# A change to a kernel

A Trainium2 kernel in Tile for eight cores. Each change is traced through the code before it is run; then its result is given, and at the end why.

## The inputs

From the reference program:

~~~python
kernel_name = 'mk_flamingo_gated_d1_seqx_r4_ab5aec'
~~~

The reference program's inputs, by name, type and shape, before any split over the cores:

~~~text
x: bfloat16 [4, 512, 512]
ctx_2048: bfloat16 [4, 1024, 512]
g_xattn: bfloat16 [1]
g_ffn: bfloat16 [1]
L0_xattn_wq: bfloat16 [512, 512]
L0_xattn_bq: bfloat16 [512]
L0_xattn_wkv: bfloat16 [1024, 512]
L0_xattn_bkv: bfloat16 [1024]
L0_xattn_wp: bfloat16 [512, 512]
L0_xattn_bp: bfloat16 [512]
L0_ffn_gate_w: bfloat16 [512, 1536]
L0_ffn_up_w: bfloat16 [512, 1536]
L0_ffn_down_w: bfloat16 [1536, 512]
L0_ffn_gate_scale: bfloat16 [1536]
L0_ffn_up_scale: bfloat16 [1536]
L0_ffn_down_scale: bfloat16 [512]
~~~

## The kernel

This version passes the check below.

~~~python
from contextlib import ExitStack
import concourse.bass as bass
from concourse import mybir
from concourse.libnrt import PhysicalAddress, get_dma_mask_from_physical
from concourse.masks import make_identity
from concourse.replica_groups import logical_to_physical_core_id
FP = mybir.dt.float32
BF = mybir.dt.bfloat16
U16 = mybir.dt.uint16
I32 = mybir.dt.int32
ACT = mybir.ActivationFunctionType
ALU = mybir.AluOpType
AX = mybir.AxisListType
PSUM = bass.MemoryType.PSUM
SUM_LO, SUM_HI = 1e-20, 1e25
MAGIC = 12582912.0
SCALE = 1.0 / (32.0 ** 0.5)
ALL8 = ("core_a", "core_b", "hbm")
BATCH = ("core_a", "core_b")
def input_shard_spec():
    return {
        "x": (BATCH, "hbm", None),
        "ctx_2048": (BATCH, "hbm", None),
        "L0_xattn_wq": ("hbm", None),
        "L0_xattn_bq": ("hbm",),
        "L0_xattn_wp": (ALL8, None),
        "L0_ffn_gate_w": (BATCH, "hbm"),
        "L0_ffn_up_w": (BATCH, "hbm"),
        "L0_ffn_down_w": (None, ALL8),
        "L0_ffn_gate_scale": ("hbm",),
        "L0_ffn_up_scale": ("hbm",),
        "L0_ffn_down_scale": (ALL8,),
    }
def _phys(arm, r):
    return logical_to_physical_core_id(arm.logical - arm.logical % 8 + r, arm.node_id_4)
def _target(arm, r):
    ph = _phys(arm, r)
    pa = PhysicalAddress.from_phys(ph, node_id=arm.node_id_4)
    return dict(
        pid=pa.pnc,
        routing_id=pa.rid,
        dma_engine_mask=get_dma_mask_from_physical(arm.pa.phys, ph),
    )
def _count(arm, src, dst):
    return bin(get_dma_mask_from_physical(_phys(arm, src), _phys(arm, dst))).count("1")
def kernel(tc, ins, outs):
    nc = tc.nc
    out = outs[0]
    V, S, G, T = nc.vector, nc.scalar, nc.gpsimd, nc.tensor
    POOL = mybir.EngineType.Pool
    with ExitStack() as st:
        sb = st.enter_context(tc.tile_pool(name="sb", bufs=1))
        wk = st.enter_context(tc.tile_pool(name="wk", bufs=2))
        pp = st.enter_context(tc.tile_pool(name="pp", bufs=4))
        ps = st.enter_context(tc.tile_pool(name="ps", bufs=1, space=PSUM))
        def s_tile():
            return ps.tile([128, 2, 512], FP, tag="s", bufs=2, name="s")
        def b_tile(dt=FP):
            return ps.tile([128, 512] if dt == FP else [128, 1024], dt, tag="b", bufs=3, name="b")
        ctx_sb = sb.tile([128, 4, 512], BF, name="ctx_sb")
        cv = ins["ctx_2048"].rearrange("a (t p) c -> p (a t) c", p=128)
        x_sb = sb.tile([128, 2, 512], BF, name="x_sb")
        xv = ins["x"].rearrange("a (t p) c -> p (a t) c", p=128)
        wq_sb = sb.tile([128, 2, 512], BF, name="wq_sb")
        wkv_sb = sb.tile([128, 4, 512], BF, name="wkv_sb", tag="wkv_sb")
        S.dma_start(out=ctx_sb[:, 0:2], in_=cv[:, 0:2])
        nc.sync.dma_start(out=x_sb[:, 0], in_=xv[:, 0])
        wqv = ins["L0_xattn_wq"].rearrange("(t p) c -> p t c", p=128)
        nc.sync.dma_start(out=wq_sb[:, 0], in_=wqv[:, 0])
        S.dma_start(out=ctx_sb[:, 2:4], in_=cv[:, 2:4])
        spid = nc.sync.partition_id()
        h256 = (spid % 2) * 256
        wkv = ins["L0_xattn_wkv"]
        bkv = ins["L0_xattn_bkv"]
        bk_sb = sb.tile([128, 2], BF, name="bk_sb")
        bq_sb = sb.tile([128, 2], BF, name="bq_sb")
        bv_b = sb.tile([128, 256], BF, name="bv_b")
        bp_b = sb.tile([128, 512], BF, name="bp_b")
        g_b = sb.tile([128, 2], BF, name="g_b")
        wp_sb = sb.tile([64, 512], BF, name="wp_sb")
        gud = sb.tile([128, 2304], BF, name="gud")
        sc_b = sb.tile([128, 1600], BF, name="sc_b")
        nc.sync.dma_start(out=wkv_sb[:, 0:2], in_=wkv[bass.ds(h256, 256), :].rearrange("(t p) c -> p t c", p=128))
        nc.sync.dma_start(out=bk_sb[:], in_=bkv[bass.ds(h256, 256)].rearrange("(t p) -> p t", p=128))
        nc.sync.dma_start(out=bq_sb[:], in_=ins["L0_xattn_bq"].rearrange("(t p) -> p t", p=128))
        nc.sync.dma_start(out=wq_sb[:, 1], in_=wqv[:, 1])
        nc.sync.dma_start(out=wkv_sb[:, 2:4], in_=wkv[bass.ds(h256 + 512, 256), :].rearrange("(t p) c -> p t c", p=128))
        nc.sync.dma_start(out=x_sb[:, 1], in_=xv[:, 1])
        nc.sync.dma_start(out=gud[:, 0:768], in_=ins["L0_ffn_gate_w"][:, :])
        nc.sync.dma_start(out=gud[:, 768:1536], in_=ins["L0_ffn_up_w"][:, :])
        nc.sync.dma_start(out=sc_b[:, 0:768], in_=ins["L0_ffn_gate_scale"][:].partition_broadcast(128))
        nc.sync.dma_start(out=sc_b[:, 768:1536], in_=ins["L0_ffn_up_scale"][:].partition_broadcast(128))
        nc.sync.dma_start(out=wp_sb[:], in_=ins["L0_xattn_wp"][:, :])
        nc.sync.dma_start(out=gud[:, 1536:2304].rearrange("p (c o) -> p c o", c=12),
                          in_=ins["L0_ffn_down_w"].rearrange("(c p) o -> p c o", p=128))
        nc.sync.dma_start(out=sc_b[:, 1536:1600], in_=ins["L0_ffn_down_scale"][:].partition_broadcast(128))
        nc.sync.dma_start(out=g_b[:, 1:2], in_=ins["g_ffn"][:].partition_broadcast(128))
        nc.sync.dma_start(out=g_b[:, 0:1], in_=ins["g_xattn"][:].partition_broadcast(128))
        nc.sync.dma_start(out=bv_b[:], in_=bkv[bass.ds(h256 + 512, 256)].partition_broadcast(128))
        nc.sync.dma_start(out=bp_b[:], in_=ins["L0_xattn_bp"][:].partition_broadcast(128))
        ms = tc.manual_schedule(engines={mybir.EngineType.PE, mybir.EngineType.Activation, mybir.EngineType.DVE, mybir.EngineType.Pool})
        ms.__enter__()
        junk = sb.tile([128, 512], BF, name="junk")
        V.memset(junk[:], 1.0)
        warm = sb.tile([128, 1], FP, name="warm")
        V.memset(warm[:], 0.0)
        S.activation(warm[:], warm[:], ACT.Tanh)
        ident = sb.tile([128, 128], BF, name="ident")
        make_identity(nc, ident[:])
        ones = sb.tile([128, 1], BF, name="ones")
        V.memset(ones[:], 1.0)
        magic = sb.tile([128, 1], FP, name="magic")
        V.memset(magic[:], MAGIC)
        onef = sb.tile([128, 1], FP, name="onef")
        V.memset(onef[:], 1.0)
        mhalf = sb.tile([128, 1], FP, name="mhalf")
        V.memset(mhalf[:], -0.5)
        tg = sb.tile([128, 2], FP, name="tg")
        bkf = sb.tile([128, 2], FP, name="bkf")
        bqf = sb.tile([128, 2], FP, name="bqf")
        ctxS = sb.tile([128, 4, 512], BF, name="ctxS")
        ctxR = sb.tile([128, 4, 512], BF, name="ctxR")
        xT = [sb.tile([128, 4, 128], BF, name=f"xT{t}") for t in range(2)]
        xR = [sb.tile([128, 4, 128], BF, name=f"xR{t}") for t in range(2)]
        payp = sb.tile([128, 4, 64], BF, name="payp")
        payg = sb.tile([128, 1536], BF, name="payg")
        payd = sb.tile([128, 12, 64], BF, name="payd")
        allp = sb.tile([128, 8, 256], BF, name="allp")
        allg = sb.tile([128, 8, 1536], BF, name="allg")
        alld = sb.tile([128, 8, 768], BF, name="alld")
        oS = [sb.tile([128, 256], BF, name=f"oS{t}") for t in range(2)]
        og = [sb.tile([128, 512], BF, name=f"og{t}") for t in range(2)]
        oR = [o[:, 256:512] for o in og]
        fin = [sb.tile([128, 512], BF, name=f"fin{t}") for t in range(2)]
        land0 = sb.tile([128, 8, 512], BF, name="land0")
        land1 = [sb.tile([128, 8, 256], BF, name=f"land1{t}") for t in range(2)]
        oS2 = [sb.tile([128, 256], BF, name=f"oS2{t}") for t in range(2)]
        og2 = [sb.tile([128, 512], BF, name=f"og2{t}") for t in range(2)]
        oR2 = [o[:, 256:512] for o in og2]
        fin2 = [sb.tile([128, 512], BF, name=f"fin2{t}") for t in range(2)]
        land2 = [sb.tile([128, 8, 512], BF, name=f"land2{t}") for t in range(2)]
        bad1 = sb.tile([1, 16], FP, name="bad1")
        bad8 = sb.tile([1, 8, 16], FP, name="bad8")
        cc = st.enter_context(tc.collective(
            replica_groups=[list(range(8))],
            shared_outs=[ctxR[:], xR[0][:], xR[1][:], allp[:], allg[:], alld[:], oR[0], oR[1],
                         land0[:], land1[0][:], land1[1][:],
                         bad8[:], oR2[0], oR2[1], land2[0][:], land2[1][:]],
            sems=16,
        ))
        s_c, s_x0, s_x1, s_wp, s_wg, s_wd, s_o0, s_o1, s_f0, s_f1, s_f2, s_bad, s_p0, s_p1, s_g0, s_g1 = cc.sems
        def pair_send(dst, src, sem):
            for arm in tc.SwitchCoreId([POOL]):
                me = arm.logical % 8
                cc.remote_dma(dst, src, remote_sem=sem, **_target(arm, me ^ 1))
                cc.wait_inc(sem, _count(arm, me ^ 1, me), acquire=[dst])
        def transpose4(dst, src_blocks, copier):
            n = src_blocks[0].shape[0]
            p = b_tile(BF)
            for k in range(4):
                T.transpose(p[:, k * n:(k + 1) * n], src_blocks[k], ident[:n, :n])
            copier(dst, p[:, 0:4 * n].rearrange("p (k n) -> p k n", k=4))
        def vcopy(o, i):
            V.tensor_copy(o, i)
        def acopy(o, i):
            S.activation(o, i, ACT.Copy)
        def ctx_tile(t):
            transpose4(ctxS[:, :, t * 128:(t + 1) * 128], [ctx_sb[:, t, k * 128:(k + 1) * 128] for k in range(4)], acopy)
        def ln_stats(src, tag):
            stt = wk.tile([128, 6], FP, name=f"st{tag}", tag="bnst")
            V.bn_stats(stt[:], src)
            return ln_rstd(stt[:], tag)
        def ln_rstd(stt, tag):
            mv = sb.tile([128, 2], FP, name=f"mv{tag}")
            V.bn_aggr(mv[:], stt)
            ve = sb.tile([128, 1], FP, name=f"ve{tag}")
            V.tensor_scalar(ve[:], mv[:, 1:2], 1e-5, None, op0=ALU.add)
            rstd = sb.tile([128, 1], FP, name=f"rstd{tag}")
            G.tensor_tensor(rstd[:], ve[:], mhalf[:], op=ALU.pow)
            return mv[:, 0:1], rstd
        def quant(dst, src, scl, sx, first=None, rest=None):
            rest = rest or V
            n, w = src.shape[0], src.shape[1]
            a = wk.tile([128, 512], FP, name="qa", tag="qa")
            if first is S:
                S.activation(a[:n, :w], src, ACT.Identity, bias=magic[:n], scale=scl)
            else:
                V.tensor_scalar(a[:n, :w], src, scl, MAGIC, op0=ALU.mult, op1=ALU.add)
            b = wk.tile([128, 512], FP, name="qb", tag="qb")
            rest.tensor_scalar(b[:n, :w], a[:n, :w], MAGIC + 127.0, MAGIC - 127.0, op0=ALU.min, op1=ALU.max)
            if sx is None:
                rest.tensor_scalar(dst, b[:n, :w], MAGIC, None, op0=ALU.subtract)
            else:
                rest.tensor_scalar(dst, b[:n, :w], MAGIC, sx, op0=ALU.subtract, op1=ALU.mult)
        xst = {}
        def x_stats(t):
            mean, rstd = ln_stats(x_sb[:, t], f"x{t}")
            xc = wk.tile([128, 512], FP, name="xc", tag="xc")
            V.tensor_scalar(xc[:], x_sb[:, t], mean, None, op0=ALU.subtract)
            am = sb.tile([128, 1], FP, name=f"am{t}")
            V.tensor_reduce(am[:], xc[:], axis=AX.X, op=ALU.max, apply_absolute_value=True)
            xst[t] = rstd, xc, am
        def x_quant(t):
            rstd, xc, am = xst[t]
            sx = sb.tile([128, 1], FP, name=f"sx{t}")
            V.tensor_scalar(sx[:], am[:], rstd[:], 1.0 / 127.0, op0=ALU.mult, op1=ALU.mult)
            V.tensor_scalar(sx[:], sx[:], 1e-8, None, op0=ALU.max)
            iv = sb.tile([128, 1], FP, name=f"iv{t}")
            V.reciprocal(iv[:], sx[:])
            V.tensor_scalar(iv[:], iv[:], rstd[:], None, op0=ALU.mult)
            xd = wk.tile([128, 512], BF, name="xd", tag="xd")
            quant(xd[:], xc[:], iv[:], sx[:])
            xst[t] = xd
        def x_out(t):
            transpose4(xT[t][:], [xst[t][:, k * 128:(k + 1) * 128] for k in range(4)], vcopy)
            pair_send(xR[t][:], xT[t][:], (s_x0, s_x1)[t])
        wqT = sb.tile([128, 4, 256], BF, name="wqT")
        wqs, wqi, wqd = [], [], []
        def wq_stats(j):
            am = sb.tile([128, 1], FP, name=f"wam{j}")
            V.tensor_reduce(am[:], wq_sb[:, j], axis=AX.X, op=ALU.max, apply_absolute_value=True)
            sw = sb.tile([128, 1], FP, name=f"wqs{j}")
            V.tensor_scalar(sw[:], am[:], 1.0 / 127.0, 1e-8, op0=ALU.mult, op1=ALU.max)
            iv = sb.tile([128, 1], FP, name=f"wiv{j}")
            V.reciprocal(iv[:], sw[:])
            wqs.append(sw)
            wqi.append(iv)
        def wq_quant(j, rest):
            wd = sb.tile([128, 512], BF, name=f"wd{j}")
            quant(wd[:], wq_sb[:, j], wqi[j][:], None, S if j == 0 else V, rest)
            wqd.append(wd)
        def wq_out(j):
            transpose4(wqT[:, :, j * 128:(j + 1) * 128], [wqd[j][:, k * 128:(k + 1) * 128] for k in range(4)], vcopy)
        wkvT = sb.tile([128, 4, 512], BF, name="wkvT")
        def wkv_tile(t, copier):
            transpose4(wkvT[:, :, t * 128:(t + 1) * 128], [wkv_sb[:, t, k * 128:(k + 1) * 128] for k in range(4)], copier)
        kT = [sb.tile([128, 1024], BF, name=f"kT{j}") for j in range(2)]
        qT = [sb.tile([128, 4, 128], BF, name=f"qT{j}") for j in range(2)]
        vS = sb.tile([128, 8, 8, 33], BF, name="vS")
        G.memset(vS[:, :, :, 32:33], 1.0)
        def ctx_rhs(half, k):
            return (ctxS, ctxR)[half][:, k, :]
        def k_proj(j, half, act):
            p = b_tile()
            for k in range(4):
                T.matmul(p[:], wkvT[:, k, j * 128:(j + 1) * 128], ctx_rhs(half, k), start=(k == 0), stop=(k == 3))
            o = kT[j][:, half * 512:(half + 1) * 512]
            if act:
                S.activation(o, p[:], ACT.Identity, bias=bkf[:, j:j + 1])
            else:
                V.tensor_scalar(o, p[:], bkf[:, j:j + 1], None, op0=ALU.add)
        def q_proj(j, slot):
            src = (xT[0], xR[0], xR[1], xT[1])[slot]
            p = b_tile()
            for k in range(4):
                T.matmul(p[:, 0:128], wqT[:, k, j * 128:(j + 1) * 128], src[:, k, :], start=(k == 0), stop=(k == 3))
            V.tensor_scalar(qT[j][:, slot, :], p[:, 0:128], wqs[j][:], bqf[:, j:j + 1], op0=ALU.mult, op1=ALU.add)
        def v_proj(kp, act):
            p = b_tile()
            for i in range(2):
                half, kk = kp // 2, (kp % 2) * 2 + i
                for k in range(4):
                    T.matmul(p[:, i * 256:(i + 1) * 256], ctx_rhs(half, k)[:, kk * 128:(kk + 1) * 128], wkvT[:, k, 256:512],
                             start=(k == 0), stop=(k == 3))
            o = vS[:, 2 * kp:2 * kp + 2, :, 0:32]
            i = p[:].rearrange("p (c h d) -> p c h d", c=2, h=8)
            if act:
                S.activation(o, i, ACT.Copy)
            else:
                V.tensor_copy(o, i)
        eb = sb.tile([128, 2304], U16, name="eb")
        em = eb[:].bitcast(BF)
        def prep_exp(lo, hi):
            V.tensor_scalar(eb[:, lo:hi], gud[:, lo:hi].bitcast(U16), 0x7F80, None, op0=ALU.bitwise_and)
            V.tensor_scalar(em[:, lo:hi], em[:, lo:hi], 2.0 ** -6, 1.5 * 2.0 ** 20, op0=ALU.max, op1=ALU.mult)
        def round_e4m3(E, lo, hi):
            t1 = wk.tile([128, 768], FP, name="t1", tag="t1")
            E.tensor_tensor(t1[:], gud[:, lo:hi], em[:, lo:hi], op=ALU.add)
            t2 = wk.tile([128, 768], FP, name="t2", tag="t2")
            E.tensor_tensor(t2[:], t1[:], em[:, lo:hi], op=ALU.subtract)
            return t2
        def bcast(dst, src, sem):
            inc = cc.remote_dma_broadcast_einops(dst[:], src, remote_sem=sem, repeat="R p f -> S p R f")
            cc.wait_inc(sem, inc, acquire=[dst[:]])
        def prep_half(E, lo):
            t2 = round_e4m3(E, lo, lo + 768)
            E.tensor_tensor(payg[:, lo:lo + 768], t2[:], sc_b[:, lo:lo + 768], op=ALU.mult)
        def prep_down():
            t2 = round_e4m3(G, 1536, 2304)
            ds2 = sb.tile([128, 64], FP, name="ds2")
            V.tensor_scalar(ds2[:], sc_b[:, 1536:1600], tg[:, 1:2], 0.5, op0=ALU.mult, op1=ALU.mult)
            G.tensor_tensor(payd[:], t2[:].rearrange("p (k i) -> p k i", k=12),
                            ds2[:].unsqueeze(1).broadcast_to([128, 12, 64]), op=ALU.mult)
        def wp_quant():
            am = sb.tile([64, 1], FP, name="wpam")
            V.tensor_reduce(am[:], wp_sb[:], axis=AX.X, op=ALU.max, apply_absolute_value=True)
            sw = sb.tile([64, 1], FP, name="wps")
            V.tensor_scalar(sw[:], am[:], 1.0 / 127.0, 1e-8, op0=ALU.mult, op1=ALU.max)
            iv = sb.tile([64, 1], FP, name="wpiv")
            V.reciprocal(iv[:], sw[:])
            wd = sb.tile([64, 512], BF, name="wpd", tag="wd0")
            quant(wd[:], wp_sb[:], iv[:], sw[:])
            xst["wp"] = wd
        def wp_out():
            transpose4(payp[:], [xst["wp"][:, k * 128:(k + 1) * 128] for k in range(4)], vcopy)
            bcast(allp, payp[:].rearrange("p k n -> p (k n)"), s_wp)
        def gate_w(k, c, base):
            o = base + (c % 6) * 128
            return allg[:, 2 * k + c // 6, o:o + 128]
        def down_w(c, r0, r1):
            return alld[:, r0:r1, c * 64:(c + 1) * 64]
        tiles = [(sl, hp, half) for sl in range(4) for half in range(2) for hp in range(4)]
        s_of, p_of, o_of = {}, {}, {}
        def qk(n):
            sl, hp, half = tiles[n]
            j, r0 = hp // 2, (hp % 2) * 64
            s = s_tile()
            for kk in range(4):
                for hh in range(2):
                    r = r0 + 32 * hh
                    T.matmul(s[:, hh, kk * 128:(kk + 1) * 128],
                             kT[j][r:r + 32, half * 512 + kk * 128: half * 512 + (kk + 1) * 128],
                             qT[j][r:r + 32, sl, :], start=True, stop=True, tile_position=(r, 0))
            s_of[n] = s
        def ex(n):
            p = pp.tile([128, 2, 512], BF, name="p", tag="p")
            S.activation(p[:], s_of.pop(n)[:], ACT.Exp, scale=SCALE)
            p_of[n] = p
        def o_tile():
            return ps.tile([128, 512], FP, tag="o", bufs=1, name="o")
        def o_view(t):
            return t[:, 0:264].rearrange("p (h d) -> p h d", h=8)
        def dummy(t, cols, start=False):
            w = 512 if start else 128
            for _ in range(cols // w):
                T.matmul(t[:, 512 - w:512], junk[:, 0:128], junk[:, 0:w], start=start, stop=True, skip_group_check=True)
        def scale_rows(dst, op, rc):
            t = wk.tile([128, 256], FP, name="on", tag="on")
            V.tensor_tensor(t[:].rearrange("p (h d) -> p h d", h=8), op[:, :, 0:32],
                            rc.unsqueeze(2).broadcast_to([128, 8, 32]), op=ALU.mult)
            V.tensor_tensor(dst, t[:], bv_b[:], op=ALU.add)
        def pv(n):
            sl, hp, half = tiles[n]
            if n % 8 == 0:
                o_of[sl] = o_tile()
            op, p = o_view(o_of[sl]), p_of.pop(n)
            for hh in range(2):
                for kk in range(4):
                    hd = hp * 2 + hh
                    T.matmul(op[:, hd, :], p[:, hh, kk * 128:(kk + 1) * 128], vS[:, half * 4 + kk, hd, :],
                             start=(n % 8 == 0 and hh == 0 and kk == 0), stop=(half == 1 and kk == 3), skip_group_check=True)
        sums = sb.tile([128, 4, 8], FP, name="sums")
        def bad_rows():
            ok = sb.tile([128, 32], FP, name="ok")
            fl = sums[:].rearrange("p s h -> p (s h)")
            V.tensor_scalar(ok[:], fl, SUM_LO, None, op0=ALU.is_ge)
            V.scalar_tensor_tensor(ok[:], fl, SUM_HI, ok[:], op0=ALU.is_le, op1=ALU.mult)
            okm = sb.tile([128, 1], FP, name="okm")
            V.tensor_reduce(okm[:], ok[:], axis=AX.X, op=ALU.min)
            bad = sb.tile([128, 1], BF, name="bad")
            V.tensor_scalar(bad[:], okm[:], -1.0, 1.0, op0=ALU.mult, op1=ALU.add)
            V.memset(bad1[:], 0.0)
            return bad
        def bad_send(bad):
            pc = o_tile()
            T.matmul(pc[0:1, 0:1], bad[:], ones[:], start=True, stop=True)
            V.tensor_copy(bad1[:, 0:1], pc[0:1, 0:1])
            inc = cc.remote_dma_broadcast_einops(bad8[:], bad1[:], remote_sem=s_bad, repeat="R p f -> S p R f")
            cc.wait_inc(s_bad, inc, acquire=[bad8[:]])
        def bad_sum():
            nbad = sb.tile([1, 1], I32, name="nbad")
            tot = sb.tile([1, 1], FP, name="tot")
            V.tensor_reduce(tot[:], bad8[:], axis=AX.XY, op=ALU.add)
            V.tensor_copy(nbad[:], tot[:])
            return nbad
        ocs = {}
        def norm_copy(sl):
            oc = ocs[sl] = wk.tile([128, 8, 33], FP, name="oc", tag="oc")
            V.tensor_copy(oc[:], o_view(o_of[sl]))
        def norm(sl, dst):
            oc = ocs[sl]
            rc = wk.tile([128, 8], FP, name="rc", tag="rc")
            V.reciprocal(rc[:], oc[:, :, 32])
            scale_rows(dst, oc, rc[:])
            V.tensor_copy(sums[:, sl, :], oc[:, :, 32])
        def norm_last(sl, dst):
            op = o_view(o_of[sl])
            rc = wk.tile([128, 8], FP, name="rc", tag="rc")
            V.reciprocal(rc[:], op[:, :, 32])
            scale_rows(dst, op, rc[:])
            S.activation(sums[:, sl, :], op[:, :, 32], ACT.Copy)
        wr = {}
        mode = {"late": False, "tail": False, "hold": False, "go": False}
        def wp_rel():
            wpr = wr[0] = sb.tile([128, 4, 512], BF, name="wpr", tag="wkv_sb")
            hh = (wr["pid"] % 2) * 128
            src = allp
            for i in range(2):
                for e in range(2):
                    off = (hh + e * 64) if i == 0 else (128 - hh + e * 64)
                    G.tensor_copy(wpr[:, 2 * i + e, :].rearrange("p (r o) -> p r o", r=8), src[:, :, bass.ds(off, 64)])
        def block(t, og, dst, v=""):
            am2 = sb.tile([128, 2], FP, name=f"oam2{v or t}")
            for i in ((0, 1) if t == 0 else (1, 0)):
                V.tensor_reduce(am2[:, i:i + 1], og[:, i * 256:(i + 1) * 256], axis=AX.X, op=ALU.max, apply_absolute_value=True)
                yield 0
            so = sb.tile([128, 1], FP, name=f"so{v or t}")
            V.tensor_tensor(so[:], am2[:, 0:1], am2[:, 1:2], op=ALU.max)
            V.tensor_scalar(so[:], so[:], 1.0 / 127.0, 1e-8, op0=ALU.mult, op1=ALU.max)
            iv = sb.tile([128, 1], FP, name=f"oiv{v or t}")
            V.reciprocal(iv[:], so[:])
            yield 0
            oq = wk.tile([128, 512], BF, name="oq", tag="xd")
            quant(oq[:], og[:], iv[:], None)
            V.tensor_scalar(so[:], so[:], tg[:, 0:1], None, op0=ALU.mult)
            yield 0
            yield 0
            oT = sb.tile([128, 4, 128], BF, name=f"oT{v or t}", tag=f"oT{0 if v else t}")
            transpose4(oT[:], [oq[:, k * 128:(k + 1) * 128] for k in range(4)], vcopy)
            yield 512
            yield 0
            nh = 2 if t else 1
            cw = [slice(h * 512 // nh, (h + 1) * 512 // nh) for h in range(nh)]
            x1 = sb.tile([128, 512], FP, name=f"x1{v or t}", tag=f"x1{0 if v else t}")
            stt = wk.tile([128, 2, 6], FP, name=f"stx{v or t}", tag="bnst2")
            pr = [b_tile() for _ in cw]
            for h, cols in enumerate(cw):
                for k in range(4):
                    T.matmul(pr[h][:, cols], oT[:, k, :], wr[0][:, k, cols], start=(k == 0), stop=(k == 3))
            for h, cols in enumerate(cw):
                V.scalar_tensor_tensor(x1[:, cols], pr[h][:, cols], so[:], xb[t][:, cols], op0=ALU.mult, op1=ALU.add)
            yield 2048
            for h, cols in enumerate(cw):
                V.bn_stats(stt[:, h, :], x1[:, cols])
            mean, rstd = ln_rstd(stt[:, 0:nh, :], f"f{v or t}")
            yield 0
            xn = wk.tile([128, 512], BF, name="xn", tag="xd")
            V.tensor_scalar(xn[:], x1[:], mean, rstd[:], op0=ALU.subtract, op1=ALU.mult)
            yield 0
            xnT = sb.tile([128, 4, 128], BF, name=f"xnT{v or t}", tag=f"xnT{0 if v else t}")
            transpose4(xnT[:], [xn[:, k * 128:(k + 1) * 128] for k in range(4)], vcopy)
            yield 512
            yield 0
            fu = sb.tile([128, 12, 128], BF, name=f"fu{v or t}", tag=f"fu{0 if v else t}")
            for g in range(3):
                at = 3 if t == 0 and g == 0 else 1
                if mode["late"]:
                    s = ps.tile([128, 512], FP, tag="s", bufs=2, name="sg")
                    pw = (s[:], b_tile()[:])
                else:
                    pw = (b_tile()[:], b_tile()[:])
                for w, base in ((0, 0), (1, 768)):
                    for c4 in range(4):
                        for k in range(4):
                            T.matmul(pw[w][:, c4 * 128:(c4 + 1) * 128], gate_w(k, g * 4 + c4, base), xnT[:, k, :],
                                     start=(k == 0), stop=(k == 3))
                        if c4 == at and w == 1 and mode["late"] and t == 0:
                            th = pp.tile([128, 512], FP, name="th", tag="p")
                            S.activation(th[:], pw[0], ACT.Tanh, scale=0.5)
                            tt = wk.tile([128, 512], FP, name="tt", tag="t2")
                            if g == 2:
                                V.scalar_tensor_tensor(tt[:], th[:], 1.0, pw[0], op0=ALU.add, op1=ALU.mult)
                                yield 512
                                continue
                            gs = pp.tile([128, 512], FP, name="gs", tag="p")
                            S.activation(gs[:], pw[0], ACT.Copy)
                            S.activation(th[:], th[:], ACT.Identity, bias=onef[:])
                            G.tensor_tensor(tt[:], th[:], gs[:], op=ALU.mult)
                        elif c4 == at and w == 1:
                            th = wk.tile([128, 512], FP, name="th", tag="qa")
                            S.activation(th[:], pw[0], ACT.Tanh, scale=0.5)
                            tt = wk.tile([128, 512], FP, name="tt", tag="qb")
                            V.scalar_tensor_tensor(tt[:], th[:], 1.0, pw[0], op0=ALU.add, op1=ALU.mult)
                        if c4 == 3 and w == 1 and mode["late"] and t == 0:
                            us = wk.tile([128, 512], FP, name="us", tag="t1")
                            S.activation(us[:], pw[1], ACT.Copy)
                            G.tensor_tensor(fu[:, g * 4:(g + 1) * 4, :].rearrange("p c n -> p (c n)"), us[:], tt[:], op=ALU.mult)
                        elif c4 == 3 and w == 1:
                            V.tensor_tensor(fu[:, g * 4:(g + 1) * 4, :].rearrange("p c n -> p (c n)"), pw[1], tt[:], op=ALU.mult)
                        yield 512
            yield -1
            ph = [b_tile() for _ in range(nh)]
            for c0, c1 in (((0, 8), (8, 12)) if t else ((0, 12),)):
                for h in range(nh):
                    cols = slice(h * 512 // nh, (h + 1) * 512 // nh)
                    for c in range(c0, c1):
                        T.matmul(ph[h][:, cols], fu[:, c, :], down_w(c, h * 8 // nh, (h + 1) * 8 // nh), start=(c == 0), stop=(c == 11))
                        if c < 11:
                            yield 512 // nh
                    if c1 == 12:
                        V.tensor_tensor(dst[:, cols], ph[h][:, cols], x1[:, cols], op=ALU.add)
                        yield 1
        def final_send(land, src, sem):
            for arm in tc.SwitchCoreId([POOL]):
                me = arm.logical % 8
                cc.remote_dma(land[:, me, :], src, remote_sem=sem, **_target(arm, 0))
                if me == 0:
                    cc.wait_inc(sem, sum(_count(arm, r, 0) for r in range(8)), acquire=[land[:]])
        def store(land, t, cols):
            with tc.If(spid == 0):
                nc.sync.dma_start(out=out.rearrange("b n c -> (b n) c").rearrange("(r q p) c -> q p r c", r=8, q=2)[t][:, :, cols],
                                  in_=land[:])
        own0, own1 = og[0][:, 0:256], og[1][:, 0:256]
        xb = []
        def run(gens, budget):
            done = 0
            while gens and done < budget and not (mode["tail"] and mode["hold"]):
                c = next(gens[0], None)
                if c is None:
                    gens.pop(0)
                elif c == 0:
                    break
                elif c < 0:
                    mode["hold"] = mode["tail"] and not mode["go"]
                else:
                    done += c
            return done
        wt = o_tile()
        dummy(wt, 3072, True)
        ctx_tile(0)
        ctx_tile(1)
        x_stats(0)
        wq_stats(0)
        dummy(wt, 512, True)
        ctx_tile(2)
        ctx_tile(3)
        pair_send(ctxR[:], ctxS[:], s_c)
        x_quant(0)
        V.tensor_copy(bkf[:], bk_sb[:])
        V.tensor_copy(bqf[:], bq_sb[:])
        dummy(wt, 1024, True)
        wkv_tile(0, acopy)
        wq_quant(0, V)
        k_proj(0, 0, True)
        wkv_tile(1, acopy)
        x_out(0)
        wq_out(0)
        wkv_tile(2, acopy)
        wkv_tile(3, acopy)
        k_proj(1, 0, True)
        wq_stats(1)
        wq_quant(1, V)
        dummy(wt, 1024, True)
        q_proj(0, 0)
        wq_out(1)
        qk(0)
        qk(1)
        prep_exp(0, 768)
        prep_half(G, 0)
        def late_consts():
            for t in range(2):
                b = sb.tile([128, 512], FP, name=f"xb{t}")
                V.scalar_tensor_tensor(b[:], bp_b[:], tg[:, 0:1], x_sb[:, t], op0=ALU.mult, op1=ALU.add)
                xb.append(b)
        def first(n):
            if n == 0:
                v_proj(0, False)
                prep_exp(768, 1536)
                x_stats(1)
                prep_half(G, 768)
            elif n == 1:
                k_proj(1, 1, True)
                v_proj(1, False)
                x_quant(1)
            elif n == 2:
                S.activation(tg[:], g_b[:], ACT.Tanh)
                v_proj(2, False)
            elif n == 3:
                v_proj(3, False)
                x_out(1)
                bcast(allg, payg[:], s_wg)
            elif n == 4:
                q_proj(0, 1)
                q_proj(1, 1)
                prep_exp(1536, 2304)
                return 1024
            elif n == 5:
                wp_quant()
                prep_down()
            elif n == 8:
                wp_out()
                wr["pid"] = G.partition_id()
                bcast(alld, payd[:].rearrange("p k i -> p (k i)"), s_wd)
                late_consts()
                return 256
            elif n in (11, 12):
                for j in range(2):
                    q_proj(j, n - 9)
                return 1024
            return 0 if n > 4 else 2048
        gens = []
        blk1 = block(1, og[1], fin[1])
        for n in range(34):
            if n < 32:
                ex(n)
            if n == 0:
                k_proj(0, 1, True)
                q_proj(1, 0)
            if n + 2 < 32:
                qk(n + 2)
            m = n - 2
            done = first(n)
            if m >= 0:
                pv(m)
                if m == 16:
                    gens.append(block(0, og[0], fin[0]))
                if m == 23:
                    norm_copy(2)
                if m == 29:
                    mode["late"] = True
                if m not in (29, 30):
                    done += run(gens, 1024 - done)
                if m in (29, 30):
                    pass
                elif m == 23:
                    dummy(b_tile(), 1024 - done, True)
                else:
                    dummy(o_of[tiles[m][0]], (1024 if m % 8 == 7 or m in (24, 25) else 768 if m > 25 else 512) - done)
                if m in (7, 15):
                    norm_copy(m // 8)
                if m == 7:
                    norm(0, own0)
                if m == 15:
                    norm(1, oS[0][:])
                    pair_send(oR[0], oS[0][:], s_o0)
                    wp_rel()
                if m == 25:
                    norm(2, oS[1][:])
                    pair_send(oR[1], oS[1][:], s_o1)
                if m == 29:
                    next(blk1)
        norm_last(3, own1)
        mode["tail"] = True
        wt = o_tile()
        run(gens, 2560)
        budgets = [2560, 1024, 512, 0, 1536, 2560, 2560, 1024]
        sent, bad = 0, None
        while True:
            c = next(blk1, None)
            if c is None:
                break
            if c == 0 and budgets:
                if len(budgets) == 3:
                    mode["hold"], mode["go"] = False, True
                want = budgets.pop(0)
                got = run(gens, want)
                if got < want and len(budgets) < 4:
                    dummy(wt, min(1024, want - got), True)
            if not gens and not sent:
                sent = 1
                final_send(land0, fin[0][:], s_f0)
            if len(budgets) == 3 and bad is None:
                bad = bad_rows()
            if len(budgets) == 2 and bad is not True:
                bad_send(bad)
                bad = True
                wt = o_tile()
            if c == 1:
                if sent == 1:
                    final_send(land1[0], fin[1][:, 0:256], s_f1)
                else:
                    final_send(land1[1], fin[1][:, 256:512], s_f2)
                sent += 1
        nbad = bad_sum()
        store(land0, 0, slice(0, 512))
        store(land1[0], 1, slice(0, 256))
        store(land1[1], 1, slice(256, 512))
        ms.__exit__(None, None, None)
        def exact(sl, dst):
            op = o_view(o_tile())
            for hd in range(8):
                j, r = hd // 4, (hd % 4) * 32
                s = s_tile()
                for half in range(2):
                    T.matmul(s[:, half, :], qT[j][r:r + 32, sl, :], kT[j][r:r + 32, half * 512:(half + 1) * 512],
                             start=True, stop=True, tile_position=(r, 0))
                mx = wk.tile([128, 1], FP, name="mx", tag="mx")
                V.tensor_reduce(mx[:], s[:], axis=AX.XY, op=ALU.max)
                V.tensor_scalar(mx[:], mx[:], -SCALE, None, op0=ALU.mult)
                p = pp.tile([128, 2, 512], BF, name="p", tag="p")
                S.activation(p[:], s[:], ACT.Exp, bias=mx[:], scale=SCALE)
                tp = b_tile(BF)
                for kc in range(8):
                    T.transpose(tp[:, kc * 128:(kc + 1) * 128], p[:, kc // 4, (kc % 4) * 128:(kc % 4 + 1) * 128], ident[:])
                pT = pp.tile([128, 8, 128], BF, name="pT", tag="p")
                V.tensor_copy(pT[:].rearrange("p k q -> p (k q)"), tp[:])
                for kc in range(8):
                    T.matmul(op[:, hd, :], pT[:, kc, :], vS[:, kc, hd, :], start=(kc == 0 and hd == 0), stop=(kc == 7),
                             skip_group_check=True)
            rc = wk.tile([128, 8], FP, name="rc", tag="rc")
            V.reciprocal(rc[:], op[:, :, 32])
            scale_rows(dst, op, rc[:])
        flag = nc.values_load(nbad[0:1, 0:1], min_val=0, max_val=1024)
        with tc.If(flag > 0):
            exact(1, oS2[0][:])
            pair_send(oR2[0], oS2[0][:], s_p0)
            exact(2, oS2[1][:])
            pair_send(oR2[1], oS2[1][:], s_p1)
            exact(0, og2[0][:, 0:256])
            exact(3, og2[1][:, 0:256])
            for t, sem in ((0, s_g0), (1, s_g1)):
                for _ in block(t, og2[t], fin2[t], "x"):
                    pass
                final_send(land2[t], fin2[t][:], sem)
                store(land2[t], t, slice(0, 512))
~~~

## The check

Each version is built for the chip and then run in the instruction-level simulator with its race detector on. The run must end, and the outputs must be finite and agree with the reference within bounds. A version can fail by a data race, a semaphore race, a deadlock, NaN or inf, wrong values, a read of memory that it has not written, or a refusal by the build. The simulator fills memory that was never written with NaN and refuses most reads of bytes that still belong to an earlier tile. Tile gives a tile its slot at its first write; tiles of one tag take their slots in the order in which the code first writes them, while other ready work may be reordered; a deadlock over slots is found when the kernel is built.

## Change 1, to the kernel above

~~~diff
--- before.py
+++ after.py
@@ -633,7 +633,7 @@
         mode["tail"] = True
         wt = o_tile()
         run(gens, 2560)
-        budgets = [2560, 1024, 512, 0, 1536, 2560, 2560, 1024]
+        budgets = [2560, 1024, 512, 0, 1024, 2560, 3072, 2048]
         sent, bad = 0, None
         while True:
             c = next(blk1, None)
~~~

### Trace

1. The one hunk rewrites `budgets`: entry 5 goes 1536→1024, entry 7 goes 2560→3072, entry 8 goes 1024→2048. No buffer, shape or semaphore is named. What moves is where block 0's generator is resumed between block 1's steps, so tags `b` (3 banks), `s`, `o` (1 bank), `t1`, `t2`, and the filler `dummy(wt, ...)` are touched.

2. State on entry. Block 0 joins `gens` at m=16. It gives 0 at m=16..20, 512 then 0 at m=21, 2048 at m=22, 0 at m=23 and 24, and 512 then 0 at m=25. Gate/up group g=0 then takes two 512 steps at each of m=26, 27, 28 and 31 (29 and 30 skip `run`). The tail's `run(gens, 2560)` does five steps of g=1. Left over: three steps of g=1, eight of g=2, the `-1`, then 12 down matmuls giving eleven 512s and a 1.

3. Block 1 gave its first 0 at m=29. Eight zeros remain, one per budget entry. Entries 1 to 4 (2560, 1024, 512, 0) are unchanged: g=1 ends, g=2 finishes w=0, and w=1 c4=0 is done. That leaves g=2's up tile `pw[1]` holding a `b` bank, with c4=1, 2, 3 to go. Block 1's `oT` transpose then takes a second `b` bank and releases it after `vcopy`.

4. Entry 5. Before, 1536 finished c4=1, 2, 3. Now 1024 does c4=1 (with `th` and `tt`) and c4=2, so `us` and the `fu` product are not yet issued. The length becomes 3 and `bad_rows` runs, as before.

5. Next, block 1 runs `pr = [b_tile() for _ in cw]` with nh=2. Do three banks suffice while `pw[1]` is open? Live tiles are `pw[1]`, `pr[0]`, `pr[1]`: exactly three. The `oT` transpose tile has been copied out by DVE, and block 1's matmuls need that copy anyway. The fourth tile in order takes the bank it freed. A strictly rotating slot choice would give `pr[1]` the bank of `pw[1]`, whose last write is later on PE, and would lock. Slots, however, come from a free pool, and `pw[1]` is not in that pool. Under that rule the step closes without a cycle.

6. Entry 6 (2560), length 3, sets `hold` False and `go` True first. Now c4=3 (512) runs, `S.activation(us...)` frees `pw[1]`, and Pool multiplies `us` by `tt` into `fu`. The `-1` leaves `hold` False because `go` is set. `ph` then takes a `b` bank and four matmuls follow: 2560 in all. Could `ph` wait for ever? Its bank comes from `pr` or `pw[1]`, whose readers are DVE's `x1` and ACT's `us`, both issued earlier. Pool's `fu` product follows `G.tensor_tensor(rstd...)`, which needs DVE's `ve`, issued after `x1`; no arrow returns to a later PE instruction. Closed.

7. Does `tt` survive the longer gap? Its tag `t2` has two slots and no other writer in the tail; block 1 uses `qa` and `qb`. `us` likewise has `t1` to itself. The values stand.

8. PSUM bits: each c4 group of `pw[1]` starts and stops within one step, so block 1's matmuls fall between completed groups. The Trainium skill's PSUM page says `first_mm` clears bits, not data, over its bank, so c4=3 leaves earlier columns intact, and `pr` lies in other banks.

9. Entry 7 (3072): block 0 has done c=0..3 and now does c=4..9. Before, it did five plus five, so both versions stand at ten matmuls. Block 1's `xnT` transpose then has `ph` beside it: two banks.

10. Entry 8 (2048): c=10 gives 512, c=11 and the add give 1, then the generator ends and is popped: got=513. Before, 1024−513=511 made `dummy` loop 0 times. Now min(1024, 1535)=1024 makes two 512-column matmuls into `wt`. Is that bank free? `bad_send` ran after entry 6; its `pc` holds the `o` bank until `V.tensor_copy(bad1...)`, already queued on DVE. `wt` was renewed after it, and Tile orders the reuse. `junk` was set to 1.0, and nothing reads `wt`.

11. `gens` is empty at entry 8 as before, so `final_send(land0, ...)` and the later sends keep their order, semaphores and counts on every core.

12. Forecast: arithmetic is the same and only interleaving moves. The riskiest access is `pr[1]`'s first write with `pw[1]` open; the freed `oT` transpose bank closes it. A slot cycle remains the only residual risk, should slots rotate.

Verdict before the run: it passes the check (chance of passing: 77 in 100).

### Result

The version passed the check.

## Why change 1 passed

A near version read memory that it had not written, or went out of bounds:

~~~text
concourse.bass_interp.WorkerFailure: Worker process crashed during simulation: 1 (exit code 1)
Worker 1 raised RuntimeError: Attempt to read data for sbuf tensor land0_182 (id: 45) accessed memory that's uninitialized
~~~

From that version to this one:

~~~diff
--- before.py
+++ after.py
@@ -634,5 +634,5 @@
         wt = o_tile()
         run(gens, 2560)
-        budgets = [2560, 1024, 512, 0, 1024, 2560, 2560, 1024]
+        budgets = [2560, 1024, 512, 0, 1024, 2560, 3072, 2048]
         sent, bad = 0, None
         while True:
~~~

The place where it could most easily have broken is `budgets` itself. Inside the tail's `while` loop block 0 is resumed only through `run(gens, want)`, once per entry, and `final_send(land0, fin[0][:], s_f0)` stands behind `if not gens and not sent:`. Code rule: the eight entries must exhaust block 0, for `store(land0, ...)` follows regardless.

After entry 5 (1024), c4=3 of g=2 is still to come. Entry 6 (2560) issues it, passes the `-1` and does down matmuls c=0 to 3. In this version 3072 does c=4 to 9; 2048 does c=10 (512) and c=11 (1), then `next` gives `None` and `gens.pop(0)` runs. `gens` is empty at 513, so land0 is sent.

The near version differs only in 2560 and 1024 there. 2560 does c=4 to 8, and 1024 stops after c=9 and c=10. c=11, its add and the pop are left, no budget remains, and `gens` never empties, so the guard never holds and no core calls `final_send` for land0. (`sent` does not stay 0: block 1's first 1 finds it at 0, takes the `else` arm for `land1[1]` and raises it.) The store then reads what no one wrote, which the message names: `land0_182`, "uninitialized".

The three `b` banks also hold: the oT transpose bank is free before `pr[1]`, while `pw[1]` is open.

The trace in hindsight. The forecast was right. Steps 9 to 11 decided it: ten matmuls done by entry 7, then 512 and 1 at entry 8, so `gens` is empty and land0 is sent. Step 12 named `pr[1]`'s first write as the riskiest access; the near run shows that a generator left undrained was the closer danger.

Step 7 is false in "no other writer in the tail": g=1's `tt` also takes tag `t2` in the tail, at c4=1 under the first budget entry. Two slots still cover it and g=2's. The same holds for "`us` likewise has `t1` to itself": g=1's `us` also takes `t1` in the tail, at c4=3 under the first budget entry, and two slots cover both.

The doubt in step 5 over rotating slots is settled for this build: both versions have 1024 at entry 5, and both reached the simulator. No run here touches the chip.

To carry over. When the budgets that drive a software-interleaved generator are changed, add up its remaining steps to the last entry and confirm that it is exhausted before the send that is gated on it, not only that its banks fit.
